# A change to a kernel

A Trainium2 kernel in Tile. Each change is traced through the code before it is run; then its result is given, and at the end why.

## The inputs

The reference program's inputs, by name, type and shape:

~~~text
x: float32 [10000, 512]
src: int32 [160000]
dst: int32 [160000]
edge_attr_8: float32 [160000, 8]
L0_gnn_gate_W: float32 [512, 4]
L0_gnn_gate_b: float32 [4]
L0_gnn_Wl: float32 [4, 2, 512, 512]
L0_gnn_bl: float32 [4, 2, 512]
L0_gnn_Wr: float32 [4, 2, 512, 512]
L1_gnn_Wq: float32 [512, 512]
L1_gnn_bq: float32 [512]
L1_gnn_Wk: float32 [512, 512]
L1_gnn_bk: float32 [512]
L1_gnn_Wv: float32 [512, 512]
L1_gnn_bv: float32 [512]
L1_gnn_Wo: float32 [512, 512]
L1_gnn_bo: float32 [512]
L1_gnn_ln_att_g: float32 [512]
L1_gnn_ln_att_b: float32 [512]
L1_gnn_ln_ff_g: float32 [512]
L1_gnn_ln_ff_b: float32 [512]
L1_gnn_W1: float32 [1024, 512]
L1_gnn_b1: float32 [1024]
L1_gnn_W2: float32 [512, 1024]
L1_gnn_b2: float32 [512]
~~~

## The kernel

This version passes the check below. Parts that the changes do not touch are left out, as marked.

~~~python
from contextlib import ExitStack
import concourse.bass as bass
import concourse.tile as tile
from concourse import mybir
from concourse._compat import with_exitstack
from concourse.masks import make_identity
F32 = mybir.dt.float32
BF16 = mybir.dt.bfloat16
I32 = mybir.dt.int32
U8 = mybir.dt.uint8
AF = mybir.ActivationFunctionType
ALU = mybir.AluOpType
# ... lines 13 to 15 left out
P = 128
D = 512
KD = D // P
NE = 4
# ... lines 20 to 22 left out
HID = 1024
# ... lines 24 to 30 left out
def rows_bcast(ap, n, offset=0):
    return bass.AP(tensor=ap.tensor, offset=ap.offset + offset, ap=[[0, P], [1, n]])
@with_exitstack
def general(ctx: ExitStack, tc: tile.TileContext, a: dict, out: bass.AP):
# ... lines 35 to 45 left out
    consts = ctx.enter_context(tc.tile_pool(name="consts", bufs=1))
# ... lines 47 to 64 left out
    eps = consts.tile([P, 1], F32, name="eps")
    nc.vector.memset(eps, EPS)
# ... lines 67 to 111 left out
            before = ps.tile([P, NB], F32, name="before")
# ... lines 113 to 263 left out
    def turned(pool, ps, src, k, name, scale=None):
        t = pool.tile([P, k, P], F32, name=name)
        for k0 in range(0, k, 4):
            pt = ps.tile([P, 4, P], F32, name="pt")
            for j in range(4):
                s = src[:, (k0 + j) * P:(k0 + j + 1) * P]
                if scale is None:
                    nc.tensor.transpose(pt[:, j, :], s, ident)
                else:
                    nc.tensor.matmul(pt[:, j, :], s, scale, start=True, stop=True)
            nc.any.tensor_copy(t[:, k0:k0 + 4, :], pt)
# ... lines 275 to 280 left out
    def normed(pool, src, name):
        st = pool.tile([P, 6], F32, name="st")
        nc.vector.bn_stats(st, src)
        mv = pool.tile([P, 2], F32, name="mv")
        nc.vector.bn_aggr(mv, st)
        rs = pool.tile([P, 1], F32, name="rs")
        nc.scalar.activation(rs, mv[:, 1:2], AF.Sqrt, bias=eps)
        nc.vector.reciprocal(rs, rs)
        t = pool.tile([P, D], F32, name=name)
        nc.vector.tensor_scalar(t, src, mv[:, 0:1], rs, op0=ALU.subtract, op1=ALU.mult)
# ... lines 291 to 299 left out
    def experts_weights(pool, layer):
        wl, wr, bl = [], [], []
        for e in range(NE):
            wl.append(load_w(pool, f"wl{layer}{e}", a["L0_gnn_Wl"][e, layer], KD, D))
            wr.append(load_w(pool, f"wr{layer}{e}", a["L0_gnn_Wr"][e, layer], KD, D))
            bl.append(load_row(pool, f"bl{layer}{e}", a["L0_gnn_bl"][e, layer]))
        return wl, wr, bl
    with tc.tile_pool(name="w_a", bufs=1) as wp:
# ... lines 308 to 311 left out
        with tc.tile_pool(name="da", bufs=3) as dp, \
             tc.tile_pool(name="dap", bufs=2, space=PSUM) as ps, \
             tc.tile_pool(name="dam", bufs=4, space=PSUM) as pm:
# ... lines 315 to 355 left out
    with tc.tile_pool(name="w_b", bufs=1) as wp:
# ... lines 357 to 362 left out
        with tc.tile_pool(name="db", bufs=2) as dp, \
             tc.tile_pool(name="dbp", bufs=3, space=PSUM) as ps, \
             tc.tile_pool(name="dbm", bufs=4, space=PSUM) as pm:
# ... lines 366 to 395 left out
    with tc.tile_pool(name="w_c", bufs=1) as wp:
        wo = load_w(wp, "wo", a["L1_gnn_Wo_T"], KD, D)
        w1 = load_w(wp, "w1", a["L1_gnn_W1_T"], KD, HID)
        w2 = load_w(wp, "w2", a["L1_gnn_W2_T"], HID // P, D)
# ... lines 400 to 403 left out
        b1 = wp.tile([P, HID // P], F32, name="b1")
        nc.sync.dma_start(b1, a["L1_gnn_b1"].rearrange("(k p) -> p k", p=P))
# ... lines 406 to 408 left out
            meta = one.tile([P, NCH, W1], F32, name="meta")
# ... lines 410 to 498 left out
        with tc.tile_pool(name="dc", bufs=3) as dp, \
             tc.tile_pool(name="dcp", bufs=3, space=PSUM) as ps, \
             tc.tile_pool(name="dcm", bufs=4, space=PSUM) as pm:
            for b in range(NB):
# ... lines 503 to 505 left out
                x1 = dp.tile([P, D], F32, name="x1")
# ... lines 507 to 515 left out
                x2 = dp.tile([P, D], F32, name="x2")
# ... lines 517 to 520 left out
                hid = dp.tile([P, HID // P, P], F32, name="hid")
                for f in range(0, HID // P, 4):
                    ph = pm.tile([P, 4, P], F32, name="pm")
                    for i in range(4):
                        for k in range(KD):
                            nc.tensor.matmul(ph[:, i, :], w1[:, k, (f + i) * P:(f + i + 1) * P],
                                             z_t[:, k, :], start=(k == 0), stop=(k == KD - 1))
                        nc.scalar.activation(hid[:, f + i, :], ph[:, i, :], AF.Silu,
                                             bias=b1[:, f + i:f + i + 1])
                po = product(pm, [(hid[:, k, :], w2[:, k, :]) for k in range(HID // P)])
# ... lines 531 to 553 left out
def fast(ctx: ExitStack, tc: tile.TileContext, a: dict, out: bass.AP, bad: bass.AP):
# ... lines 555 to 568 left out
    consts = ctx.enter_context(tc.tile_pool(name="fconst", bufs=1))
# ... lines 570 to 576 left out
    eps = consts.tile([P, 1], F32, name="eps")
    nc.vector.memset(eps, EPS)
# ... lines 579 to 627 left out
    def normed(pool, src, name):
        st = pool.tile([P, 6], F32, name="st")
        nc.vector.bn_stats(st, src)
        mv = pool.tile([P, 2], F32, name="mv")
        nc.vector.bn_aggr(mv, st)
        rs = pool.tile([P, 2], F32, name="rs")
        nc.scalar.activation(rs[:, 0:1], mv[:, 1:2], AF.Sqrt, bias=eps)
        nc.vector.reciprocal(rs[:, 0:1], rs[:, 0:1])
        nc.vector.scalar_tensor_tensor(rs[:, 1:2], mv[:, 0:1], -1.0, rs[:, 0:1],
                                       op0=ALU.mult, op1=ALU.mult)
        t = pool.tile([P, D], F32, name=name)
        nc.scalar.activation(t, src, AF.Identity, scale=rs[:, 0:1], bias=rs[:, 1:2])
# ... lines 640 to 657 left out
    with tc.tile_pool(name="win", bufs=1) as one, tc.tile_pool(name="win2", bufs=2) as two, \
# ... lines 659 to 686 left out
        for t in range(T):
# ... lines 688 to 717 left out
            for c in range(CAP):
                for src, to in ((loc, loc_t[t]), (idx, idx_t[t])):
                    pt = ps.tile([P, P], F32, name="pt", bufs=4)
                    nc.tensor.transpose(pt, src[:, c * P:(c + 1) * P], ident)
                    nc.any.tensor_copy(to[:, :, c], pt)
# ... lines 723 to 843 left out
    def gates(gp, b0, b1):
        n = b1 - b0
        gate = gate_w[:, b0:b1, :]
        mx = gp.tile([P, n], F32, name="mx")
        nc.vector.tensor_reduce(mx, gate, axis=AX.X, op=ALU.max)
        nc.vector.tensor_sub(gate, gate, mx[:, :, None].to_broadcast([P, n, NE]))
        nc.scalar.activation(gate, gate, AF.Exp)
        nc.vector.tensor_reduce(mx, gate, axis=AX.X, op=ALU.add)
        nc.vector.reciprocal(mx, mx)
        nc.vector.tensor_mul(gate, gate, mx[:, :, None].to_broadcast([P, n, NE]))
# ... lines 854 to 856 left out
        for e in range(NE):
            for j in range(NE):
                if j == e:
                    continue
                nc.vector.tensor_tensor(c1, gate[:, :, j], gate[:, :, e],
# ... lines 862 to 864 left out
        at = at512[:, b0:b1]
        nc.vector.memset(pick[:, :, b0:b1, :], 0.0)
        nc.vector.memset(at, 0.0)
        for pair, to in PAIR_AT.items():
            nc.vector.tensor_mul(c1, rank[:, :, pair[0]], rank[:, :, pair[1]])
            nc.vector.scalar_tensor_tensor(at, c1, float(to * D), at, op0=ALU.mult, op1=ALU.add)
            for i in range(2):
                p = pick[:, i, b0:b1, SEQ[to + i]]
                nc.vector.tensor_add(p, p, c1)
        for i in range(2):
            nc.vector.tensor_mul(rank, pick[:, i, b0:b1, :], gate)
            nc.vector.tensor_reduce(gsel[:, i, b0:b1], rank, axis=AX.X, op=ALU.add)
    with tc.tile_pool(name="p1w", bufs=1) as wp, tc.tile_pool(name="p1g", bufs=1) as gp, \
         tc.tile_pool(name="p1k", bufs=1) as kp, tc.tile_pool(name="p1", bufs=2) as dp, \
         tc.tile_pool(name="p1a", bufs=2, space=PSUM) as pa, \
         tc.tile_pool(name="p1m", bufs=4, space=PSUM) as pm, \
# ... lines 881 to 904 left out
        def gather(s, rows):
            rounds = [(b, c) for b in range(2 * s, min(2 * s + 2, NB)) for c in range(CAP)]
            for r, (b, c) in enumerate(rounds):
# ... lines 908 to 910 left out
                    slots = dp.tile([P, NQ, W], F32, name="slots")
# ... lines 912 to 926 left out
                if c == CAP - 1:
                    ag = dp.tile([P, D], F32, name="ag")
                    nc.scalar.activation(ag, p_ag, AF.Copy, scale=iv)
                    rows.append((b, xb, ag))
# ... lines 931 to 943 left out
        def conv(tt, e, n):
            h = dp.tile([P, KD, 2 * P], F32, name="h", bufs=4)
            for f in range(KD):
                ph = pm.tile([P, D], F32, name="mm")
                for i, w in enumerate((wl[e], wr[e])):
                    for k in range(KD):
                        nc.tensor.matmul(ph[:, :n], w[:, k, f * P:(f + 1) * P], tt[:, i, k, :n],
                                         start=(i + k == 0), stop=(i == 1 and k == KD - 1))
                nc.scalar.activation(h[:, f, :n], ph[:, :n], AF.Relu, bias=bl[:, e, f:f + 1])
# ... lines 953 to 969 left out
        def side(e, f):
            if planned:
                drive(scat, 2 if f < KD - 1 else 1)
            elif f < KD - 1 or e % 2:
                counted = planning[0] > NPR
                for _ in range(1 if counted else 4):
                    planning[0] += 1
                    if next(plan, 1):
                        planned.append(1)
                        return
        with tc.manual_schedule(engines={ET.PE, ET.DVE, ET.Activation, ET.Pool}):
# ... lines 981 to 984 left out
            for s in range(NSB):
# ... lines 986 to 997 left out
                h.append(conv(tt, 1, n))
                products(s, h[0], 0, n)
                drive(more, 1)
                h.append(conv(tt, 2, n))
                drive(more, 1)
                products(s, h[1], 1, n)
                h.append(conv(tt, 3, n))
# ... lines 1005 to 1016 left out
    with ExitStack() as p2:
        wp = p2.enter_context(tc.tile_pool(name="p2w", bufs=1))
        pm = p2.enter_context(tc.tile_pool(name="p2m", bufs=3, space=PSUM))
# ... lines 1020 to 1035 left out
        bias, onesb = bias_rows(wp, [a["L0_gnn_bl"][e, 1] for e in range(NE)]
                                + [a[f"L1_gnn_b{n}"] for n in "qkv"], fold)
        gp = p2.enter_context(tc.tile_pool(name="p2g", bufs=1))
        dp = p2.enter_context(tc.tile_pool(name="p2", bufs=2))
# ... lines 1040 to 1058 left out
            at = dp.tile([P, NQ, CAP], F32, name="at")
# ... lines 1060 to 1072 left out
        def project(b, z):
# ... lines 1074 to 1081 left out
            for i in (1, 2, 0):
# ... lines 1083 to 1086 left out
                nc.tensor.matmul(po, onesb, bias[:, NE + i, :], start=False, stop=True)
# ... lines 1088 to 1093 left out
                else:
# ... lines 1095 to 1097 left out
                    nc.scalar.activation(q3[:, 0, :], po, AF.Copy, scale=s)
                    nc.vector.scalar_tensor_tensor(left, po, s, q3[:, 0, :],
                                                   op0=ALU.mult, op1=ALU.subtract)
                    nc.scalar.copy(q3[:, 1, :], left)
                    nc.vector.tensor_sub(q3[:, 2, :], left, q3[:, 1, :])
                    nc.sync.dma_start(q_all[b].rearrange("t p d -> p t d"), q3)
        with tc.manual_schedule(engines={ET.PE, ET.Pool}):
            AHEAD = 2
            ahead = {b: fetch(b) for b in range(min(AHEAD, NB))}
            for i in range(YB):
                pull(i)
            pending = iter(())
            for b in range(NB):
                s, i = divmod(b, 2)
                xb = load_x(dp, b)
                p_ag = [pa.tile([P, D], F32, name="p_ag") for _ in range(2)]
                oh = ahead[b][0]
                def rounds(cs):
                    for c in cs:
                        for v in range(2):
                            for j in range(NQ):
                                g = ybuf[((b * CAP + c) * NQ + j) % YB]
                                nc.tensor.matmul(p_ag[v][j * W:(j + 1) * W, :],
                                                 oh[:, j * CAP + c, :], g[:, v * D:(v + 1) * D],
                                                 start=(c == 0), stop=(c == CAP - 1))
                        for j in range(NQ):
                            pull((b * CAP + c) * NQ + j + YB)
                t = [dp.tile([P, D], F32, name=f"t{v}", bufs=1) for v in range(2)]
                def own(e):
                    hb = dp.tile([P, KD, P], F32, name="hb", bufs=6)
                    nc.sync.dma_start(hb, h_tab[s, :, e, :, i * P:(i + 1) * P])
                    pr = pm.tile([P, D], F32, name="mm")
                    for k in range(KD):
                        nc.tensor.matmul(pr, hb[:, k, :], wr[e][:, k, :], start=(k == 0),
                                         stop=False)
                    nc.tensor.matmul(pr, onesb, bias[:, e, :], start=False, stop=True)
                    for v in range(2):
                        if e == 0:
                            nc.vector.tensor_scalar(t[v], pr, pick[:, v, b, e:e + 1], None,
                                                    op0=ALU.mult)
                        else:
                            nc.vector.scalar_tensor_tensor(t[v], pr, pick[:, v, b, e:e + 1], t[v],
                                                           op0=ALU.mult, op1=ALU.add)
                rounds(range(3))
                drive(scat, 4)
                drive(pending, 1)
                own(0)
                own(1)
                if b + AHEAD < NB:
                    ahead[b + AHEAD] = fetch(b + AHEAD)
                rounds(range(3, CAP))
                drive(scat, 3)
                own(2)
                own(3)
                drive(pending, 1)
                for v in range(2):
                    nc.vector.scalar_tensor_tensor(t[v], p_ag[v], inv_deg[:, b:b + 1], t[v],
                                                   op0=ALU.mult, op1=ALU.add)
                    nc.scalar.activation(t[v], t[v], AF.Relu, scale=gsel[:, v, b:b + 1])
                    nc.vector.tensor_add(xb, xb, t[v])
                x1 = normed(dp, xb, "x1")
                nc.sync.dma_start(x1_all[b * P:(b + 1) * P, :], x1)
                pending = project(b, normed(dp, x1, "z"))
            drive(pending, 2)
            drive(scat, C)
    mid.close()
    with ExitStack() as p3:
        wp = p3.enter_context(tc.tile_pool(name="p3w", bufs=1))
        pf_ = p3.enter_context(tc.tile_pool(name="p3f", bufs=1, space=PSUM))
        banks = [pf_.tile([P, D], F32, name=f"bank{i}") for i in range(2)]
        wo = wp.tile([P, NQ, D], F32, name="wo")
        for f in range(2):
            nc.sync.dma_start(wo[f * DH:(f + 1) * DH], a["L1_gnn_Wo_T"][f * 4 * DH:(f + 1) * 4 * DH]
                              .rearrange("(h d) n -> d h n", d=DH))
        w1 = load_w(wp, "w1", a["L1_gnn_W1_T"], KD, HID)
        w2 = load_w(wp, "w2", a["L1_gnn_W2_T"], HID // P, D, nc.scalar)
        b1 = load_cols(wp, "b1", a["L1_gnn_b1"])
        ln_g = load_cols(wp, "ln_g", a["L1_gnn_ln_ff_g"])
        ln_b = load_cols(wp, "ln_b", a["L1_gnn_ln_ff_b"])
        pb = banks[0]
        for f in range(HID // P):
            for k in range(KD):
# ... lines 1180 to 1185 stand in the diff
        identb = wp.tile([P, P], BF16, name="identb")
        nc.vector.tensor_copy(identb, ident)
        over = wp.tile([P, CAP * H], F32, name="over")
        nc.gpsimd.memset(over, 0.0)
        spread = wp.tile([P, 1], F32, name="spread")
        nc.gpsimd.memset(spread, -SPREAD)
        gp = p3.enter_context(tc.tile_pool(name="p3g", bufs=1))
        dp = p3.enter_context(tc.tile_pool(name="p3", bufs=2))
        px = p3.enter_context(tc.tile_pool(name="p3x", bufs=2, space=PSUM))
        turns = pf_.tile([P, D], F32, name="turns")
        wide_t, tops = turns[:, :P], turns[:, P:P + H]
        hot_t = turns.bitcast(BF16)[:, 2 * (P + H):2 * (P + H) + CAP * P].rearrange(
            "p (c n) -> p c n", n=P)
        sums = pf_.tile([P, D], F32, name="sums")
        acc = sums[:, :2 * VH].rearrange("p (f v) -> p f v", v=VH)
        att_p = sums[:, 2 * VH:2 * VH + P]
        KB = 4
        OWN = 3
        kvb = [gp.tile([P, CAP, KVW], F32, name=f"kv{i}") for i in range(KB)]
        for t in kvb:
            nc.gpsimd.memset(t, 0.0)
        wide = [gp.tile([P, P], F32, name=f"wide{i}") for i in range(2)]
        for t in wide:
            nc.vector.memset(t, 0.0)
        blocks, queries, rest = {}, {}, {}
        def open_block(b):
            if b >= NB:
                return
            meta = dp.tile([P, BC, WP], F32, name="meta", bufs=3)
            nc.sync.dma_start(meta, slots1[:, b * BC:(b + 1) * BC, :])
            oh = dp.tile([P, BC, 3, W], BF16, name="oh", bufs=3)
            nc.vector.tensor_tensor(oh[:, :, 0, :], meta[:, :, 1:2].to_broadcast([P, BC, W]),
                                    iota_w[:, None, :].to_broadcast([P, BC, W]), op=ALU.is_equal)
            nc.scalar.copy(oh[:, :, 1:, :], oh[:, :, 0:1, :].to_broadcast([P, BC, 2, W]))
            blocks[b] = meta, oh
        def open_query(b):
            if b < NB:
                q = dp.tile([3 * W, NQ, D], BF16, name="q")
                for t in range(3):
                    nc.sync.dma_start(q[t * W:(t + 1) * W],
                                      q_all[b, t].rearrange("(j n) d -> n j d", n=W))
                queries[b] = q
        def open_rest(b):
            if b < NB:
                x1 = dp.tile([P, D], F32, name="x1")
                nc.sync.dma_start(x1, x1_all[b * P:(b + 1) * P, :])
                att_t = dp.tile([P, NQ, NQ, W], F32, name="att_t")
                rest[b] = x1, att_t
        def pull(w, cs):
            if w >= NW:
                return
            b, j = divmod(w, NQ)
            for c in cs:
                nc.gpsimd.indirect_dma_start(
                    out=kvb[w % KB][:, c, :], out_offset=None, in_=kv_all[:],
                    in_offset=bass.IndirectOffsetOnAxis(
                        ap=blocks[b][0].bitcast(I32)[:, j * CAP + c, 0:1], axis=0),
                    bounds_check=NP - 1, oob_is_err=False)
        def turn_hots(w):
            b, j = divmod(w, NQ)
            for c in range(CAP):
                nc.tensor.transpose(hot_t[:3 * W, c, :], blocks[b][1][:, j * CAP + c, :, :]
                                    .rearrange("p t n -> p (t n)"), identb)
            oh_t = dp.tile([3 * W, CAP, P], BF16, name="oh_t", bufs=4)
            nc.scalar.copy(oh_t, hot_t[:3 * W])
            return oh_t
        WO, TURN, UP, DOWN = 0.9, 0.6, 0.86, 0.9
        pairs = {}
        def front(b):
            x1, att_t = rest.pop(b)
            bank = yield from take()
            po = banks[bank]
            for h in range(NQ):
                yield WO
                nc.tensor.matmul(po, att_t[:, h, :, :].rearrange("p j n -> p (j n)"), wo[:, h, :],
                                 start=(h == 0), stop=False)
            nc.tensor.matmul(po, onesb, bias[:, 0, :], start=False, stop=True)
            yield 0
            yield 0
            x2 = dp.tile([P, D], F32, name="x2", bufs=4)
            nc.vector.tensor_add(x2, po, x1)
# ... lines 1267 to 1273 stand in the diff
            yield 0
            yield 0
            yield TURN
            i = b % 2
            if i == 0:
                pairs[b // 2] = dp.tile([P, KD, 2 * P], F32, name="z_t"), []
            z_t, mine = pairs[b // 2]
            pt = po.rearrange("p (k n) -> p k n", n=P)
            for k in range(KD):
                nc.tensor.transpose(pt[:, k, :], z[:, k * P:(k + 1) * P], ident)
            nc.scalar.copy(z_t[:, :, i * P:(i + 1) * P], pt)
            unused.append(bank)
            mine.append((b, x2))
            if i or b == NB - 1:
                jobs.append(Job(back(*pairs.pop(b // 2))))
        def back(z_t, mine):
# ... lines 1290 to 1295 stand in the diff
                for k in range(KD):
                    if k % 2 == 0:
# ... lines 1298 to 1305 stand in the diff
                for k in range(HID // P):
                    yield DOWN
                    nc.tensor.matmul(po, hid[:, k, i * P:(i + 1) * P], w2[:, k, :],
# ... lines 1309 to 1314 stand in the diff
            nc.vector.tensor_add(x2, x2, banks[bank])
            unused.append(bank)
# ... lines 1317 to 1323 stand in the diff
            nc.sync.dma_start(out[b * P:b * P + n, :], o[:n, :])
        unused = [0, 1]
        def take():
# ... lines 1327 to 1345 stand in the diff
            wd = wide[w % 2]
            nc.vector.tensor_reduce(wd[:, :H], s.rearrange("p c h -> p h c"), axis=AX.X, op=ALU.max)
            yield
            nc.tensor.transpose(wide_t, wd, ident)
            yield
            top = dp.tile([P, 1], F32, name="top")
            nc.vector.tensor_reduce(top, wide_t, axis=AX.X, op=ALU.max)
            yield
            nc.tensor.matmul(tops, top.to_broadcast([P, P]), ident[:, :H], start=True, stop=True)
            yield
            nc.vector.tensor_tensor(s, s, tops[:, None, :].to_broadcast([P, CAP, H]),
                                    op=ALU.subtract)
            p = dp.tile([P, CAP, H], F32, name="p")
            nc.scalar.activation(p, s, AF.Exp)
            far = dp.tile([P, CAP * H], F32, name="far")
            nc.scalar.activation(far, s.rearrange("p c h -> p (c h)"), AF.Relu, scale=-1.0,
                                 bias=spread)
            ohp = dp.tile([P, CAP, H, W], F32, name="ohp")
            k = j * CAP
            def weighted(eng, c0, c1):
                n = c1 - c0
                eng.tensor_tensor(ohp[:, c0:c1], oh[:, k + c0:k + c1, 0:1, :]
                                  .to_broadcast([P, n, H, W]),
                                  p[:, c0:c1, :, None].to_broadcast([P, n, H, W]), op=ALU.mult)
            weighted(nc.gpsimd, OWN, CAP)
            nc.gpsimd.tensor_tensor(over, over, far, op=ALU.add)
            yield
            weighted(nc.vector, 0, OWN)
            yield
            kv = kvb[w % KB]
            for c in range(CAP):
                for f in range(2):
                    for h in range(4):
                        v = D + (f * 4 + h) * VH
                        nc.tensor.matmul(acc[h * W:(h + 1) * W, f, :], ohp[:, c, f * 4 + h, :],
                                         kv[:, c, v:v + VH], start=(c == 0 and f == 0),
                                         stop=(c == CAP - 1 and f == 1), skip_group_check=True)
            yield
            den = dp.tile([P, 2], F32, name="den")
            nc.vector.tensor_scalar(den, acc[:, :, DH], 1e-30, None, op0=ALU.max)
            nc.vector.reciprocal(den, den)
            att = dp.tile([P, 2, DH], F32, name="att")
            for f in range(2):
                nc.scalar.activation(att[:, f, :], acc[:, f, :DH], AF.Copy, scale=den[:, f:f + 1])
            yield
            nc.tensor.transpose(att_p, att.rearrange("p f d -> p (f d)"), ident)
            nc.scalar.copy(rest[b][1][:, :, j, :], att_p.rearrange("p (h n) -> p h n", n=W))
            if j == NQ - 1:
                jobs.insert(0, Job(front(b)))
            yield
        jobs = []
        credit = [0.0]
        class Job:
            def __init__(self, steps):
                self.steps = steps
                self.cost = next(steps)
        def advance(rate):
            credit[0] = min(credit[0], 0.5) + rate
            for job in list(jobs):
                free = True
                while job.cost is not None and (free if job.cost == 0
                                                else rate and credit[0] >= 0.5 * job.cost):
                    free = free and job.cost > 0
                    credit[0] -= job.cost
                    job.cost = next(job.steps, None)
                if job.cost is None:
                    jobs.remove(job)
        with tc.manual_schedule(engines={ET.PE, ET.DVE, ET.Activation, ET.Pool}):
            for b in range(2):
                open_block(b)
            open_query(0)
            for w in range(KB):
                pull(w, range(CAP))
            hots = {w: turn_hots(w) for w in range(2)}
            one, two, three = iter(()), iter(()), iter(())
            qe = {}
            GROUPS = [(0, 1), (2, 3), (4,)]
            def expand(w, g):
                if w < NW:
                    b, j = divmod(w, NQ)
                    qe[w, g] = px.tile([P, 2, D], F32, name="qe")
                    for i, c in enumerate(GROUPS[g]):
                        nc.tensor.matmul(qe[w, g][:, i, :], hots[w][:, c, :], queries[b][:, j, :],
                                         start=True, stop=True)
            expand(0, 0)
            expand(0, 1)
            EARLY, LATE = 2.6, 2.4
            for w in range(NW + 3):
                b, j = divmod(w, NQ)
                kv = kvb[w % KB]
                def score(g):
                    if w < NW:
                        cs = GROUPS[g]
                        k = kv[:, cs[0]:cs[-1] + 1, :D]
                        nc.vector.tensor_tensor(k, qe.pop((w, g))[:, :len(cs), :], k, op=ALU.mult)
                advance(EARLY)
                score(0)
                next(two, 1)
                expand(w, 2)
                advance(0)
                next(one, 1)
                score(1)
                next(one, 1)
                next(two, 1)
                expand(w + 1, 0)
                score(2)
                next(one, 1)
                if w >= 2:
                    pull(w - 2 + KB, range(CAP))
                advance(0)
                next(three, 1)
                if w + 2 < NW:
                    hots[w + 2] = turn_hots(w + 2)
                expand(w + 1, 1)
                advance(LATE)
                first = iter(())
                if w < NW:
                    s = dp.tile([P, CAP, H], F32, name="s")
                    nc.vector.tensor_reduce(s, kv[:, :, :D].rearrange("p c (h d) -> p c h d", h=H),
                                            axis=AX.X, op=ALU.add)
                    nc.vector.tensor_add(s, s, blocks[b][0][:, j * CAP:(j + 1) * CAP, 2:])
                    first = weigh(w, s)
                    next(first)
                next(first, 1)
                next(two, 1)
                one, two, three = first, one, two
                if j == 1:
                    open_block(b + 2)
                    open_query(b + 1)
# ... lines 1475 to 1480 stand in the diff
        pf = banks[0][:, :4]
        nc.tensor.matmul(pf, ones, fail, start=True, stop=True)
        nc.vector.tensor_reduce(bad, pf, axis=AX.X, op=ALU.add)
@with_exitstack
def gnn_kernel(ctx: ExitStack, tc: tile.TileContext, a: dict, out: bass.AP):
    nc = tc.nc
    with tc.tile_pool(name="flag", bufs=1) as fl:
        bad = fl.tile([P, 1], F32, name="bad")
        fast(tc, a, out, bad)
        bad_i = fl.tile([P, 1], I32, name="bad_i")
        nc.vector.tensor_copy(bad_i, bad)
        flag = nc.values_load(bad_i[0:1, 0:1])
        with tc.If(flag > 100000):
            general(tc, a, out)
_INS = ['x', 'src', 'dst', 'edge_attr_8', 'L0_gnn_gate_W', 'L0_gnn_gate_b', 'L0_gnn_Wl', 'L0_gnn_bl',
        'L0_gnn_Wr', 'L1_gnn_Wq', 'L1_gnn_bq', 'L1_gnn_Wk', 'L1_gnn_bk', 'L1_gnn_Wv', 'L1_gnn_bv',
        'L1_gnn_Wo', 'L1_gnn_bo', 'L1_gnn_ln_att_g', 'L1_gnn_ln_att_b', 'L1_gnn_ln_ff_g',
        'L1_gnn_ln_ff_b', 'L1_gnn_W1', 'L1_gnn_b1', 'L1_gnn_W2', 'L1_gnn_b2']
_TURNED = {'L1_gnn_Wq', 'L1_gnn_Wk', 'L1_gnn_Wv', 'L1_gnn_Wo', 'L1_gnn_W1', 'L1_gnn_W2'}
def kernel(**inputs):
    import numpy as _np
    import concourse.bacc as _bacc
    from concourse.bass_utils import run_bass_kernel_spmd as _run
    nc = _bacc.Bacc("TRN2", target_bir_lowering=False, num_devices=1)
    arrays, args = {}, {}
    for name in _INS:
        v = _np.asarray(inputs[name])
        if name in _TURNED:
            name, v = f"{name}_T", v.T
        if v.dtype.kind in "iu":
            v = v.astype(_np.int32)
        v = _np.ascontiguousarray(v)
        arrays[f"in_{name}_dram"] = v
        args[name] = nc.dram_tensor(f"in_{name}_dram", v.shape, mybir.dt.from_np(v.dtype),
                                    kind="ExternalInput").ap()
    out = nc.dram_tensor("out_0_dram", args["x"].shape, F32, kind="ExternalOutput").ap()
    with tile.TileContext(nc) as tc:
        gnn_kernel(tc, args, out)
    r = _run(nc, [arrays], core_ids=[0])
    return r.results[0]["out_0_dram"]
~~~

## The check

Each version is built for the chip and then run in the instruction-level simulator with its race detector on. The run must end, and the outputs must be finite and agree with the reference within bounds. A version can fail by a data race, a semaphore race, a deadlock, NaN or inf, wrong values, a read of memory that it has not written, or a refusal by the build. The simulator fills memory that was never written with NaN and refuses most reads of bytes that still belong to an earlier tile. Tile gives a tile its slot at its first write; tiles of one tag take their slots in the order in which the code first writes them, while other ready work may be reordered; a deadlock over slots is found when the kernel is built. The race detector takes semaphore waits and drains, with what follows from them, as order. Queue order serves between TensorE's matmuls and transposes, except in the row-tile case below; on another engine it does not order a compute instruction's write after an earlier compute instruction's read, whatever the distance. It also counts as data races, when nothing orders them, two engines on one PSUM bank and 32-partition quadrant, reads included; two matmuls from different row tiles of one tiling mode into one bank and quadrant; and two Pool instructions in which different Q7 cores both read or both write the same 16 partitions, the cores being counted from each operand's start partition. A wait on an engine's compute instruction covers its earlier compute instructions. Most reads of SBUF or PSUM bytes last written under another tensor's name are refused, padding included.

## Change 1, to the kernel above

~~~diff
--- before.py
+++ after.py
@@ -1180,6 +1180,7 @@
                 nc.tensor.matmul(pb[:, f:f + 1], w1[:, k, f * P:(f + 1) * P], ln_b[:, k:k + 1],
                                  start=(k == 0), stop=(k == KD - 1))
         nc.vector.tensor_add(b1, b1, pb[:, :HID // P])
+        nc.vector.tensor_scalar(b1, b1, 0.5, None, op0=ALU.mult)
         for k in range(KD):
             nc.vector.tensor_scalar(w1[:, k, :], w1[:, k, :], ln_g[:, k:k + 1], None, op0=ALU.mult)
         bias, onesb = bias_rows(wp, [a["L1_gnn_bo"], a["L1_gnn_b2"]], lambda full: None)
@@ -1267,7 +1268,7 @@
             yield 0
             st = dp.tile([P, 6], F32, name="st")
             nc.vector.bn_stats(st, x2)
-            rs, mean = yield from scale(st)
+            rs, mean = yield from scale(st, True)
             z = dp.tile([P, D], F32, name="z")
             nc.scalar.activation(z, x2, AF.Identity, scale=rs, bias=mean)
             nc.gpsimd.tensor_tensor(x2, x2, x1, op=ALU.add)
@@ -1290,6 +1291,7 @@
             m = P * len(mine)
             yield 0
             bank = yield from take()
+            done = []
             hid = dp.tile([P, HID // P, 2 * P], F32, name="hid", bufs=1)
             for f in range(HID // P):
                 ph = banks[bank][:, (f % 2) * 2 * P:(f % 2) * 2 * P + m]
@@ -1298,8 +1300,14 @@
                         yield UP
                     nc.tensor.matmul(ph, w1[:, k, f * P:(f + 1) * P], z_t[:, k, :m],
                                      start=(k == 0), stop=(k == KD - 1))
-                nc.scalar.activation(hid[:, f, :m], ph, AF.Silu, bias=b1[:, f:f + 1])
+                th = dp.tile([P, 2 * P], F32, name="th")
+                nc.scalar.activation(th[:, :m], ph, AF.Tanh, scale=0.5, bias=b1[:, f:f + 1])
+                nc.scalar.activation(hid[:, f, :m], ph, AF.Identity, scale=0.5,
+                                     bias=b1[:, f:f + 1])
+                jobs.append(Job(gate(hid[:, f, :m], th[:, :m], done)))
             unused.append(bank)
+            while len(done) < HID // P:
+                yield 0
             for i, (b, x2) in enumerate(mine):
                 bank = yield from take()
                 po = banks[bank]
@@ -1309,6 +1317,10 @@
                                      start=(k == 0), stop=False)
                 nc.tensor.matmul(po, onesb, bias[:, 1, :], start=False, stop=True)
                 jobs.append(Job(tail(b, x2, bank)))
+        def gate(x, th, done):
+            yield 0
+            nc.vector.scalar_tensor_tensor(x, th, 1.0, x, op0=ALU.add, op1=ALU.mult)
+            done.append(1)
         def tail(b, x2, bank):
             yield 0
             yield 0
@@ -1317,7 +1329,7 @@
             yield 0
             st = dp.tile([P, 6], F32, name="st")
             nc.vector.bn_stats(st, x2)
-            rs, mean = yield from scale(st)
+            rs, mean = yield from scale(st, False)
             o = dp.tile([P, D], F32, name="o")
             nc.scalar.activation(o, x2, AF.Identity, scale=rs, bias=mean)
             n = min(P, N - b * P)
@@ -1327,19 +1339,29 @@
             while not unused:
                 yield 0
             return unused.pop(0)
-        def scale(st):
+        def scale(st, lead):
             yield 0
-            mv = dp.tile([P, 2], F32, name="mv")
+            mv = dp.tile([P, 2], F32, name="mv", bufs=6)
             nc.vector.bn_aggr(mv, st)
+            rs = dp.tile([P, 2], F32, name="rs", bufs=6)
+            roots.append((rs, mv))
             yield 0
-            rs = dp.tile([P, 2], F32, name="rs")
-            nc.scalar.activation(rs[:, 0:1], mv[:, 1:2], AF.Sqrt, bias=eps)
+            if lead:
+                take_roots()
+            while any(r[0] is rs for r in roots):
+                yield 0
+            yield 0
             yield 0
             nc.vector.reciprocal(rs[:, 0:1], rs[:, 0:1])
             nc.vector.scalar_tensor_tensor(rs[:, 1:2], mv[:, 0:1], -1.0, rs[:, 0:1],
                                            op0=ALU.mult, op1=ALU.mult)
             yield 0
             return rs[:, 0:1], rs[:, 1:2]
+        roots = []
+        def take_roots():
+            for rs, mv in roots:
+                nc.scalar.activation(rs[:, 0:1], mv[:, 1:2], AF.Sqrt, bias=eps)
+            roots.clear()
         def weigh(w, s):
             b, j = divmod(w, NQ)
             oh = blocks[b][1]
@@ -1475,6 +1497,7 @@
                     open_rest(b)
             while jobs:
                 advance(5.0)
+                take_roots()
         low = dp.tile([P, 1], F32, name="low")
         nc.vector.tensor_reduce(low, over, axis=AX.X, op=ALU.max)
         nc.vector.tensor_scalar(fail[:, 3:4], low, 0.0, None, op0=ALU.is_gt)
~~~

### Trace

1. The hunks in order.
 - Setup: `b1` ([P, 8], pool `p3w`) is halved in place on VectorE.
 - `front`: calls `scale(st, True)`.
 - `back`: gains a list `done`. The Silu becomes Tanh into a new tile `th` ([P, 256] F32, `dp`, 2 slots) plus Identity into `hid`. One `gate` job is added per f, and then a wait for `done` to reach 8.
 - `gate`: one VectorE instruction, `(th + 1) * x`.
 - `tail`: calls `scale(st, False)`.
 - `scale`: `mv` and `rs` get 6 slots. The Sqrt moves into `take_roots`, which only a lead caller runs.
 - Drain loop: calls `take_roots()` after each `advance(5.0)`.

2. Arithmetic. With b halved, `th = tanh(0.5 ph + 0.5 b)` and `x = 0.5 ph + 0.5 b`, so `(th + 1) x` is v·sigmoid(v) for v = ph + b, the Silu. The halving follows `tensor_add(b1, b1, pb)`, and `b1` is used only in `back`. The values close.

3. Operands of the new instructions. `gate` reads `th` and `hid` in SBUF, all 128 partitions from 0, so both inputs start in one quadrant. `th[:, :m]` is written by Tanh over the same m columns before it is read. Both activations read PSUM with a [P,1] bias, which ScalarE allows. `rs[:, 0:1]` is written by Sqrt before the reciprocal, because the loop `while any(r[0] is rs for r in roots)` holds the job until the Sqrt is emitted. Legal.

4. Question: can `th` with 2 slots lock ScalarE? In the drain, credit reaches 5.5, which allows six UP steps in one `advance`, so at least f, f+1 and f+2 are emitted before gate f. Tanh f+2 waits for gate f, which VectorE meets in the next `advance`. For a cycle, a VectorE instruction ahead of gate f must need ScalarE work behind Tanh f+2. A reciprocal comes two or more advances after its Sqrt, hence after gate f. No cycle here.

5. How jobs step. In `advance`, a job may consume one zero-cost step per call, and, if the rate is not zero, costed steps while credit is at least half the cost. Each iteration calls E (2.6), 0a, 0b, L (2.4), and credit carries over up to 0.5. `weigh(w)` inserts `front(b)` on its ninth step, in iteration w+3 between 0b and L. Fronts therefore come every NQ = 4 iterations.

6. A front created in iteration 0 with idle credit: L0 has 2.9 and takes three WO. E1 takes the fourth and one zero step. 0a1 emits `tensor_add(x2, po, x1)`, 0b1 `bn_stats`, L1 `bn_aggr` with the append to `roots`, and E2 runs `take_roots`. The reciprocal is at 0b2, z at L2, and TURN runs at L3. So x2 is first written one iteration after creation, and the roots are taken at E, two after.

7. Who else takes roots in the main loop? `if lead: take_roots()` is the only caller there. A tail's Sqrt is emitted only when a later front reaches its E. Question: can a tail be parked past the point where its `x2` slot is wanted? The tag is `x2 = dp.tile([P, D], F32, name="x2", bufs=4)`. Each x2 lives until its tail's `nc.scalar.activation(o, x2, ...)`, which needs `rs`.

8. The first pair, blocks 0 and 1, counted from front 1's creation as iteration 0. Its `back` is appended at L3.
 - E4: credit 3.1, four UP (f0, f1). The gates run at 0a4.
 - L4: front 2 has been inserted at index 0. Credit 2.06, two WO, 0.26 left.
 - E5: 2.86, two WO, one UP. L5: 2.6, three UP (8 in all). E6: three (11). L6: three (14).
 - E7: the last two UP (16). `done` is 6 when `back` tests it; gate 6 runs at E7, gate 7 at 0a7, and `back` passes at 0b7, taking a bank.
 - L7: 2.9, TURN of front 2, three DOWN. E8: 2.2, two DOWN (5).
 - L8: front 3 inserted; three WO use the credit. E9: 2.7, one WO, two DOWN (7).
 - L9: the eighth DOWN; `jobs.append(Job(tail(0, ...)))`.

9. Tail 0: E10 consumes its first zero step, 0a10 emits its add, 0b10 `bn_stats`, and L10 `bn_aggr` and `roots.append`. Front 3 was created in iteration 8, so by step 6 it runs `take_roots` at E10. Tail 0 enters `roots` in the same iteration but three advances later, and misses it. Tail 1 is later still, as `back` waits for a bank until 0b10.

10. The next taker is front 4, inserted in iteration 12. Its `nc.vector.tensor_add(x2, po, x1)` comes near iteration 13 and its `take_roots` only after that `bn_aggr`. At that add the x2 tiles of blocks 0, 1, 2 and 3 are all live: 0 and 1 in parked tails, 2 and 3 in the second pair, whose `back` has only just begun. All four slots are held.

11. Follow the wait. x2 of block 4 gets its slot when x2 of block 0 is released, which needs tail 0's `o` activation. That needs `nc.vector.reciprocal(rs[:, 0:1], ...)` of tail 0. That instruction is written after front 4's `take_roots`, so after front 4's add. VectorE is listed in `tc.manual_schedule(engines={ET.PE, ET.DVE, ET.Activation, ET.Pool})`, so its order is the written one, and the Trainium skill says VectorE is strict FIFO. The add waits for a release that waits for a reciprocal behind it: a cycle.

12. Did the earlier form have this? There the Sqrt was emitted by the tail itself one step after `bn_aggr`, so x2 of block 0 was freed around iteration 11 or 12, before front 4. The parking is new, and 6 slots for `rs` and `mv` do not help `x2`.

13. Condition: the cycle needs a front 4, that is NB of at least 5. NB's line is left out. With a smaller NB the drain's `take_roots` would free the tails.

14. Remaining places. `hid` has one slot and a second `back` could start while the first waits for `done`, but the backs are 8 iterations apart and the first reaches its DOWN steps within four. `st` is released at `bn_aggr`. `th` adds 2 KiB per partition in two slots; the pool total cannot be formed.

15. Weighing: the arithmetic and operands hold, and `th` is safe. The x2 cycle follows from the written order alone, whatever the engine timing, given five or more blocks. The forecast is a deadlock over the `x2` slots, found when the kernel is built.

Verdict before the run: it deadlocks (chance of passing: 10 in 100).

### Result

The version deadlocked.

~~~text
DeadlockException: Deadlock detected!
Tile meta_45247 (needed by I-45248, InstDMACopy from kernel.py::1216) is waiting for a slot of tag 'meta' (without tag= or offset=, a tile's tag is its name) of pool 'p3' (bufs=3); all of that tag's slots are held by meta_43790, meta_44286, meta_44734.
Tile x1_45256 (needed by I-45257, InstDMACopy from kernel.py::1232) is waiting for a slot of tag 'x1' (without tag= or offset=, a tile's tag is its name) of pool 'p3' (bufs=2); all of that tag's slots are held by x1_44295, x1_44743.
Tile x2_44877 (needed by I-44878, InstTensorTensor from kernel.py::1267) is waiting for a slot of tag 'x2' (without tag= or offset=, a tile's tag is its name) of pool 'p3' (bufs=4); all of that tag's slots are held by x2_43054, x2_43482, x2_43928, x2_44409.
Tile q_45701 (needed by I-45702, InstDMACopy from kernel.py::1226) is waiting for a slot of tag 'q' (without tag= or offset=, a tile's tag is its name) of pool 'p3' (bufs=2); all of that tag's slots are held by q_44739, q_45252.
If the tiles on a line above must be live at the same time, raise bufs= for their tag or give some of them another tag.
  line 1540, in kernel: with tile.TileContext(nc) as tc:
~~~

## Trying a fix

Steps 9 to 11 found it: `x2_44877` at line 1267 is front 4's add, and `x2_43054`, `x2_43482`, `x2_43928` and `x2_44409` are blocks 0 to 3. The `meta`, `x1` and `q` lines are DMAs caught behind that stall. A front must secure a freed slot, releasing parked roots meanwhile.

~~~diff
--- before.py
+++ after.py
@@ -1254,4 +1254,8 @@
         pairs = {}
         def front(b):
+            while len(held) == 4:
+                take_roots()
+                yield 0
+            held.append(b)
             x1, att_t = rest.pop(b)
             bank = yield from take()
@@ -1333,7 +1337,9 @@
             o = dp.tile([P, D], F32, name="o")
             nc.scalar.activation(o, x2, AF.Identity, scale=rs, bias=mean)
+            held.remove(b)
             n = min(P, N - b * P)
             nc.sync.dma_start(out[b * P:b * P + n, :], o[:n, :])
         unused = [0, 1]
+        held = []
         def take():
             while not unused:
~~~

A fifth `x2` is now written only after an earlier block's `o` activation, so the slot wait points backwards in the written order. The waiting front holds no bank, and no SBUF is added. Front 4 starts about one iteration later, against roughly five iterations of slack on `att_t`. The shifted job order could still meet `hid`, `th` or `st`, and a pool total or value fault may have been hidden; a pass is likely. Chance of passing: 80 in 100.

The patched version passed the check.

The run confirms that the build and the check pass; the patched version was not run on a chip. The patch cures the fault: a freed slot now precedes the fifth `x2` in the written order. A waiting front takes its bank and writes its WO matmuls later, and some batching is lost, since waiting fronts take roots on their own. The literal 4 must not exceed the `bufs` of `x2`. That the DMA lines are knock-on is likely, not shown.

## Why change 1 failed

The rule comes from the code and the message: a slot wait must not depend on an instruction written later on the same engine when `tc.manual_schedule` fixes that engine's order. Before the change, the `AF.Sqrt` that each `scale` wrote for itself protected these lines, because no tail then depended on a later front.

On a chip. The build stops while the instructions are being ordered, so no program exists and nothing reaches a chip.

The trace in hindsight. The forecast was right, and steps 9 to 11 decided it. The credit counts of steps 6 and 8 were recounted and hold, as do the zero-cost steps of step 9.

One count in step 8 is false: when `back` tests `done` at E7 it holds 5, not 6, because f5 and f6 both end at L6, so gates 5 and 6 both run at E7, after `back`. Gate 7 still runs at 0a7 and `back` still passes at 0b7, so nothing later changes.

Step 13 rested on NB, whose line is left out. The message settles that doubt: four x2 tiles are held and another waits. Step 4's `th` and step 14's `hid` keep their slot counts in the patched version, which builds and passes.

To carry over. When a change defers a job's instruction until a later job triggers it, check whether a tile that needs a slot the parked jobs still hold is first written before the instructions that release that slot. Count the live tiles against `bufs` at that write, in the fixed order of a manual schedule.
